# A change to a kernel

A Trainium2 kernel in raw Bass. Each change is traced through the code before it is run; then its result is given, and at the end why.

## The kernel

This version passes the check below. Parts that the changes do not touch are left out, as marked.

~~~python
from contextlib import ExitStack
from itertools import zip_longest
import numpy as np
import concourse.bass as bass
from concourse import mybir
ALU = mybir.AluOpType
ACT = mybir.ActivationFunctionType
AX_X = mybir.AxisListType.X
F32 = mybir.dt.float32
I32 = mybir.dt.int32
BF16 = mybir.dt.bfloat16
P = 128
B, SEQ, HS = 2, 1024, 128
H, D = 16, 8
BLK = 64
TT = SEQ // P
G = B * TT
E, F = 8, 512
# ... lines 19 to 34 stand in the diff
ROOT_STEPS = 3
NQ = 4
ROWS6 = 6 * D
ROWS9 = ROWS6 + 3
NSLOT = 6
Q_HI, Q_MID, Q_LO = (0, 1, 2), (3, 4), (5,)
K_HI, K_MID, K_LO = (0, 3, 5), (1, 4), (2,)
NR, NE = 2, 3
RING = 8
ALL, LOW, UPP = (0, P), (0, BLK), (BLK, P)
# ... lines 45 to 83 left out
        L.max_acts.append(dict(tiles=(j, j + 1), n=320, mms=[m for i in (0, 1) for m in turns(
            lambda off: window(j + i, off, 512 * i))]))
    L.max_acts.append(dict(tiles=(TT - 1,), n=256, mms=turns(lambda off: window(TT - 1, off, 0))))
# ... lines 87 to 94 left out
    first = [dict(n=512, mms=[(ALL, i * P, (t * P, P), (0, 1, 0, P)) for i, t in enumerate(range(4 * s, 4 * s + 4))])
             for s in range(2)]
# ... lines 97 to 133 left out
    first, final = {}, {}
# ... lines 135 to 148 left out
NORM_STEPS = [("RES", 0, 0), ("RES", 1, 1)] + [("SUM", (0, i), 2 + i) for i in range(TT // 2)] + [("ROOT", 0, 6)] + \
    [("SCALE", (0, i), 9 + i) for i in range(TT // 2)]
NORM_LATE = [("SCALE", (1, i), 2 * i) for i in range(TT // 2)] + [("FBO", 0, 9), ("FBO", 1, 11)]
# ... lines 152 to 158 stand in the diff
def between(steps, li, b, t0, pace=1.0):
    return [(t0 + pace * t, 9, kind, li, b, k) for kind, k, t in steps]
def plan(layers):
# ... lines 162 to 170 left out
    acts, exp_at, exp_end, i = [], [], [], 0
    for v in range(2 * UNITS):
        li, u = divmod(v, UNITS)
# ... lines 174 to 181 left out
        first = min(j for j, at in enumerate(beats) if at >= half + LEAD - 0.5)
# ... lines 183 to 185 left out
        for j, steps in enumerate(L.exp_acts):
# ... lines 187 to 200 left out
        li, u = divmod(v, UNITS)
# ... lines 202 to 209 left out
    acts += between(QKV_STEPS, 1, 1, exp_end[UNITS - 1] + 46, 2.4)
    acts += between(NORM_LATE, 1, 1, exp_end[UNITS - 1] + 130, 2)
# ... lines 212 to 223 stand in the diff
        kind, li, u, k = key
# ... lines 225 to 227 left out
        elif kind in BY_DVE or key[:3] == ("PJQ", 0, 0):
            dve[key] = len(dve)
        elif kind in BY_ACT:
            act[key] = len(act)
    return dve, act
def build(nc, x, Wq, bq, Wk, bk, Wv, bv, ln1_g, ln1_b, ln2_g, ln2_b, fwq, fbq, fwk, fbk, fwv, fbv, fwo, fbo,
          gate_w, gate_b, w1, b1, w2, b2, out):
    LAYERS = [mark_ends(block_layer()), mark_ends(full_layer())]
    ACTS = plan(LAYERS)
    DRING, ARING = ring_tables(ACTS, LAYERS)
    with ExitStack() as ctx:
        def sb(name, shape, dt=F32):
            return ctx.enter_context(nc.sbuf_tensor(name, shape, dt))
        def pb(name, shape, dt=F32):
            return ctx.enter_context(nc.psum_tensor(name, shape, dt))
        def sem(name):
            return ctx.enter_context(nc.semaphore(name))
        X = sb("X", [P, G, HS])
        X1 = sb("X1", [P, G, HS])
        CTX = sb("CTX", [P, TT, B, H * D])
        XT = sb("XT", [P, G * P])
        HN2 = sb("HN2", [P, G, ROW])
        VST = sb("VST", [P, TT, B, H * D])
        QS = sb("QS", [P, B, NSLOT, 2, SEQ], BF16)
        QKT = sb("QKT", [P, NQ, 2, SEQ], BF16)
        TQ = [sb(f"TQ{i}", [P, 512]) for i in range(4)]
# ... lines 254 to 258 left out
        WO = sb("WO", [P, GATED])
# ... lines 260 to 264 left out
        GC2 = sb("GC2", [P, 3])
# ... lines 266 to 270 left out
        B2S = sb("B2S", [3, E * HS], BF16)
        B1C = sb("B1C", [P, E * FC])
        PIDX = sb("PIDX", [P, 1])
        RATIO = sb("RATIO", [P, TT])
        IDF = sb("IDF", [P, P])
# ... lines 276 to 281 left out
        MT = [sb(f"MT{i}", [6 * TT, P], BF16) for i in range(2)]
        OS = sb("OS", [P, 512])
        RS = sb("RS", [P, 32])
        ST = sb("ST", [P, G, 6])
        MV = sb("MV", [P, G, 2])
        VE = sb("VE", [P, G])
        SD = sb("SD", [P, G])
        RD = sb("RD", [P, G])
# ... lines 290 to 293 left out
        LM = sb("LM", [P, TT])
# ... lines 295 to 347 stand in the diff
        s_ident = sem("s_ident"); s_init = sem("s_init"); s_const = sem("s_const"); s_rank = sem("s_rank")
        s_wt = sem("s_wt"); s_wready = sem("s_wready"); s_bscaled = sem("s_bscaled")
        s_dfill = sem("s_dfill"); s_dread = sem("s_dread"); s_afill = sem("s_afill"); s_aread = sem("s_aread")
# ... lines 351 to 354 left out
        s_av = sem("s_av"); s_oe = sem("s_oe"); s_rs = sem("s_rs")
        s_dve = sem("s_dve")
        s_var = sem("s_var"); s_stat = sem("s_stat"); s_norm = sem("s_norm")
# ... lines 358 to 372 stand in the diff
        LAST_MAX = [(len(L.max_acts) - 1, 1) for L in LAYERS]
        LAST_EXP = [(len(L.exp_steps) - 1, 0) for L in LAYERS]
        def before(per, v):
            return per[0] * min(v, UNITS) + per[1] * max(v - UNITS, 0)
# ... lines 377 to 383 left out
        def wait(eng, s, value):
            if value > 0:
                eng.wait_ge(s, value)
        def wait_out(eng, key):
            if key in DRING:
                eng.wait_ge(s_dread, DRING[key] + 1)
            else:
                eng.wait_ge(s_aread, ARING[key] + 1)
        def wait_filled(eng, key):
            if key in DRING:
                eng.wait_ge(s_dfill, DRING[key] + 1)
            else:
                eng.wait_ge(s_afill, ARING[key] + 1)
        def bank(key):
            return RB[DRING[key] % NR] if key in DRING else EX[ARING[key] % NE]
# ... lines 399 to 418 left out
        def _(sp):
# ... lines 420 to 440 left out
            for i, v in enumerate((ln2_g, ln2_b, fbo)):
                sp.dma_start(GC2[:, i:i + 1], v.unsqueeze(1)).then_inc(s_small, 16)
            for i, v in enumerate((ln1_g, ln1_b)):
# ... lines 444 to 455 stand in the diff
                    b = u // PAIRS
# ... lines 457 to 468 left out
                    for h, head in enumerate(heads_of(u)):
                        sp.dma_start(QKT[64 * h:64 * h + ROWS6, v % NQ, :, :].rearrange("r w t -> r (w t)"),
                                     QS[head * D:(head + 1) * D, b, :, :, :].rearrange("d s w t -> d (s w t)")
# ... lines 472 to 480 stand in the diff
                if kind == "MT":
                    wait_out(sp, (kind, li, u, k))
                    i, n = rows_of(v, k)[0], TT // (1 + li)
                    for h in range(2):
# ... lines 485 to 492 stand in the diff
                        sp.dma_start(B2S[i:i + 1, :], B2P[i][:]).then_inc(s_b2s, 16)
            for act_ in ACTS:
# ... lines 495 to 514 stand in the diff
            nc.gpsimd.memset(IDB[:], 0.0).then_inc(s_rank, 1)
# ... lines 516 to 538 left out
            for e in range(1, E):
                nc.gpsimd.memset(LESS[:, e, 0:e], float(P)).then_inc(s_less, 1)
# ... lines 541 to 550 stand in the diff
                    w, half = k
# ... lines 552 to 620 left out
                if kind == "SUMS":
                    pool.wait_ge(s_woe, 2 * u + k + 1)
                    g0 = u * TT + 4 * k
                    nc.gpsimd.tensor_tensor(HN2[:, g0:g0 + 4, HS:2 * HS], X[:, g0:g0 + 4, :], X1[:, g0:g0 + 4, :],
                                            ALU.add).then_inc(s_sums, 1)
                if kind == "SCAT":
# ... lines 627 to 637 stand in the diff
                        ins = nc.gpsimd.tensor_tensor(B2R[:].rearrange("p (e n) -> p e n", e=E),
# ... lines 639 to 642 left out
                    elif k == 2:
                        ins = nc.gpsimd.tensor_tensor(B2R[:], B2R[:], B2P[0][:], ALU.subtract)
                    elif k == 3:
                        ins = nc.gpsimd.tensor_copy(B2P[1][:], B2R[:])
                    else:
                        ins = nc.gpsimd.tensor_tensor(B2P[2][:], B2R[:], B2P[1][:], ALU.subtract)
# ... lines 649 to 663 left out
                if kind == "MS":
# ... lines 665 to 676 left out
                    nc.gpsimd.tensor_tensor(m[:, :, 2, :], r, m[:, :, 1, :], ALU.subtract).then_inc(s_split, 1)
            for act_ in ACTS:
# ... lines 679 to 690 stand in the diff
            nc.scalar.mul(WQKV[:, 0:HS], EX[2][:, 0:HS], SCALE).then_inc(s_wready, 1)
            nc.scalar.copy(WQKV[:, HS:3 * HS], EX[2][:, HS:3 * HS]).then_inc(s_wready, 1)
            scaled = [False]
            def do(kind, li, u, k):
# ... lines 695 to 728 left out
                if kind == "EXP":
                    j, h = k
                    for e in LAYERS[li].exp_acts[j]:
                        n = LAYERS[li].exp_steps[e]["n"]
                        at = before(NX, v) + e
                        if at >= RING:
                            old = at - RING
                            ov = old // NX[0] if old < UNITS * NX[0] else UNITS + (old - UNITS * NX[0]) // NX[1]
                            act.wait_ge(s_av, before(NAV, ov) + av_group_of(ov // UNITS, old - before(NX, ov)) + 1)
# ... lines 738 to 743 stand in the diff
                    (i, used), n = rows_of(v, k), 6 * TT // (1 + li)
                    wait(act, s_mrow[i], 32 * used)
                    nc.scalar.copy(MT[i][0:n, :], ps[:].bitcast(BF16)[0:n, 0:P]).then_inc(s_aread, 1)
                if kind == "SCALE" and (li, u) == (2, 1):
                    act.wait_ge(s_stat, 1)
                    for t in (2 * k[1], 2 * k[1] + 1):
                        g = u * TT + t
                        nc.scalar.activation(HN2[:, g, 0:HS], X[:, g, :], ACT.Identity, bias=NMR[:, t:t + 1],
                                             scale=RD[:, t:t + 1]).then_inc(s_norm, 1)
# ... lines 753 to 759 left out
                do(*act_)
# ... lines 761 to 784 stand in the diff
        def _(dve):
            chain = [0]
            def link(ins):
                chain[0] += 1
                ins.then_inc(s_dve, 1)
                dve.wait_ge(s_dve, chain[0])
            def step(ins):
                chain[0] += 1
                ins.then_inc(s_dve, 1)
# ... lines 794 to 799 left out
            def root_guess(v, y, t):
                link(nc.vector.tensor_scalar(t.bitcast(I32), v.bitcast(I32), 1, None, ALU.logical_shift_right))
                return nc.vector.tensor_scalar(y.bitcast(I32), t.bitcast(I32), -1.0, float(0x5f3759df), ALU.mult, ALU.add)
            def root(v, y, t):
                for _ in range(ROOT_STEPS):
                    link(nc.vector.scalar_tensor_tensor(t, y, -0.5, y, ALU.mult, ALU.mult))
                    link(nc.vector.tensor_tensor(t, t, v, ALU.mult))
                    link(nc.vector.scalar_tensor_tensor(y, t, 1.5, y, ALU.add, ALU.mult))
            def tiles_of(count, tl, s):
                link(nc.vector.tensor_tensor(CMP8[:], count.unsqueeze(2).broadcast_to([P, E, TT]),
                                             KC[:, 0:TT].unsqueeze(1).broadcast_to([P, E, TT]), ALU.is_gt))
                link(nc.vector.tensor_reduce(tl, CMP8[:], AX_X, ALU.add))
                link(nc.vector.tensor_tensor(CMP8[:], tl.unsqueeze(1).broadcast_to([P, E, E]), LESS[:], ALU.mult))
                link(nc.vector.tensor_reduce(s, CMP8[:], AX_X, ALU.add))
            def per_tile(x):
                return x.unsqueeze(1).broadcast_to([P, TT, E])
            def do(kind, li, u, k):
# ... lines 817 to 903 left out
                if kind == "ARG":
                    rank = per_tile(RANK[:])
# ... lines 906 to 912 stand in the diff
                    link(nc.vector.tensor_tensor(LG[:], LG[:], per_tile(GB[:]), ALU.add))
                    link(nc.vector.tensor_reduce(LM[:], LG[:], AX_X, ALU.max))
# ... lines 915 to 919 left out
                if kind == "CNT":
                    ps = bank((kind, li, u, k))
                    past = ps[:, 0:TT * E].rearrange("p (t e) -> p t e", e=E)
# ... lines 923 to 951 stand in the diff
                    if k == (0, 0):
# ... lines 953 to 959 left out
                if kind == "OT":
# ... lines 961 to 969 left out
                    nc.vector.tensor_tensor(CTX[:, :, b, 4 * p * D:4 * (p + 1) * D].rearrange("p t (r d) -> p t r d", d=D),
                                            cells[:, :, 0:D].rearrange("p (t r) d -> p t r d", r=4),
                                            RS[:].rearrange("p (t r) -> p t r", r=4).unsqueeze(3).broadcast_to([P, TT, 4, D]),
# ... lines 973 to 1022 stand in the diff
            pe.wait_ge(s_w, 16 * 3)
            for i in range(3):
                pe.transpose(EX[2][:, i * P:(i + 1) * P], WRAW[:, i, :], IDF[:]).then_inc(s_wt, 1)
            def claim(key):
                if key in DRING:
                    wait(pe, s_dread, DRING[key] - NR + 1)
                else:
                    wait(pe, s_aread, ARING[key] - NE + 1)
# ... lines 1031 to 1036 stand in the diff
                if n == 1:
                    return line[:, c0:c0 + width]
# ... lines 1039 to 1043 left out
            def do(kind, li, u, k):
# ... lines 1045 to 1113 left out
                if kind == "CNT":
# ... lines 1115 to 1117 left out
                    pe.matmul(ps[:, 0:n], TRI[:], oh, start=True, stop=False, skip_group_check=True)
                    for t in range(1, TT + 1):
# ... lines 1120 to 1125 stand in the diff
                    if k == 0:
# ... lines 1127 to 1188 left out
            for i, act_ in enumerate(ACTS):
# ... lines 1190 to 1195 left out
                else:
# ... lines 1197 to 1243 stand in the diff
_NAMES = ['L0_attn_' + n for n in _INS] + ['L0_ffn_' + n for n in _FFN]
def kernel(**inputs):
# ... lines 1246 to 1251 left out
    for name in _NAMES:
        a = _np.ascontiguousarray(inputs[name])
        arrays[f"in_{name}_dram"] = a
        args.append(nc.dram_tensor(f"in_{name}_dram", a.shape, _mybir.dt.from_np(a.dtype), kind="ExternalInput").ap())
# ... lines 1256 to 1259 left out
~~~

## The check

Each version is built for the chip and then run in the instruction-level simulator with its race detector on. The run must end, and the outputs must be finite and agree with the reference within bounds. A version can fail by a data race, a semaphore race, a deadlock, NaN or inf, wrong values, a read of memory that it has not written, or a refusal by the build. The simulator fills memory that was never written with NaN and refuses most reads of bytes that still belong to an earlier tile.

## Change 1, to the kernel above

~~~diff
--- before.py
+++ after.py
@@ -19,16 +19,16 @@
 FC = F // P
 PAIRS = H // 2
 UNITS = B * PAIRS
-SLOTS = G + E - 1
+SB = TT + E - 1
+SLOTS = B * SB
 ROW = 2 * HS + 1
 GATED = HS + E
-NHT, NYB, NYT = 4, 3, 12
-STAGED = 13
-CHUNKS = [(i, min(i + 4, SLOTS)) for i in range(0, SLOTS, 4)]
-SUM_CHUNKS = [(i, min(i + 8, SLOTS)) for i in range(0, SLOTS, 8)]
-NORM_GROUPS = [(0, 4), (4, 8), (8, 12), (12, 16), (16, 20), (20, 22), (22, 23)]
-W2_AT = F
-WEXP = F + FC * HS
+NHT, NYB = 4, 6
+CHUNKS = [(i, min(i + 4, SB)) for i in range(0, SB, 4)]
+SUM_CHUNKS = [(0, 8), (8, SB)]
+NORM_GROUPS = ([(0, 4), (4, 8), (8, 12), (12, SB)], [(0, 4), (4, 8), (8, 11), (11, 13), (13, SB)])
+NW0, NW1 = 6, 8
+ROUTED = 4
 FAR = 4096
 SCALE = float(np.float32(1.0 / np.sqrt(D)))
 EPS = 1e-5
@@ -152,7 +152,20 @@
 POST_STEPS = [("CT", 0, 0), ("CT", 1, 2), ("WO", 0, 4), ("WO", 1, 6)] + \
     [("SUM", (0, i), 8 + i) for i in range(TT // 2)] + [("ROOT", 0, 12)] + \
     [("SCALE", (0, i), 17 + i) for i in range(TT // 2)] + [("SUMS", 0, 15), ("SUMS", 1, 16)]
-ROUTE_STEPS = [("ARG", 0, 0), ("CNT", 0, 4), ("SCAT", 0, 6)]
+ROUTE_STEPS = [("ARG", 0, 0), ("CNT", 0, 4), ("SCAT", 0, 6), ("EJ", 0, 7)]
+def last_steps():
+    steps = [("XG", 0, 0), ("CT", 1, 0), ("CT", 1, 1), ("UP", 0, 0), ("WO", 1, 0), ("WO", 1, 1)]
+    steps += [("SUM", 1, (0, i)) for i in range(TT // 2)] + [("ROOT", 1, 0), ("SUMS", 1, 0), ("SUMS", 1, 1)]
+    for n in range(1, SB + 1):
+        if n < SB:
+            if n % 4 == 0:
+                steps.append(("XG", 0, n // 4))
+            steps.append(("UP", 0, n))
+        if n == ROUTED:
+            steps += [("ARG", 1, 0)] + [("SCALE", 1, (0, i)) for i in range(TT // 2)] + \
+                [("CNT", 1, 0), ("SCAT", 1, 0), ("EJ", 1, 0)]
+        steps.append(("DN", 0, n - 1))
+    return steps
 UNIT_LEN = (9.0, 19.2)
 LEAD = 7.0
 START = 17.0
@@ -212,12 +225,11 @@
     acts += between(POST_STEPS, 2, 0, exp_end[UNITS + PAIRS - 1] + 4, 1.5)
     acts += between(ROUTE_STEPS, 2, 0, max_at[2 * UNITS] + 1.5)
     acts += [(max_at[UNITS + 2] + 10 + 4 * i, 9, "B2", 2, 0, i) for i in range(6)]
-    acts += between(POST_STEPS, 2, 1, exp_end[2 * UNITS - 1] + 100, 1)
-    acts += between(ROUTE_STEPS, 2, 1, exp_end[2 * UNITS - 1] + 130, 1)
+    acts += [(exp_end[2 * UNITS - 1] + 100 + i, 9, kind, 2, u, k) for i, (kind, u, k) in enumerate(last_steps())]
     acts.sort(key=lambda a: a[:2])
     return [a[2:] for a in acts]
 BY_DVE = ("MAX", "OT", "PJV", "WO", "FOLD", "CNT")
-BY_ACT = ("MT", "XT", "CT", "PJQ")
+BY_ACT = ("MT", "XT", "CT", "PJQ", "XG", "UP", "DN")
 def ring_tables(acts, layers):
     dve, act = {}, {}
     for key in acts:
@@ -295,53 +307,46 @@
         OH = sb("OH", [P, TT + 1, E], BF16)
         RANK = sb("RANK", [P, E])
         PREF = sb("PREF", [P, TT, E])
-        PAST = sb("PAST", [P, TT, E])
         CMP8 = sb("CMP8", [P, E, E])
         LESS = sb("LESS", [P, E, E])
         TL = [sb(f"TL{i}", [P, E]) for i in range(B)]
         S128 = [sb(f"S128{i}", [P, E]) for i in range(B)]
-        HOLE = sb("HOLE", [P, E])
-        FILL = sb("FILL", [P, E])
-        FRESH = sb("FRESH", [P, E])
-        OVER = sb("OVER", [P, E])
-        ENDS = sb("ENDS", [P, 2 * E])
+        ENDS = sb("ENDS", [P, E])
         POSF = sb("POSF", [P, G])
         POS = sb("POS", [P, G], mybir.dt.uint32)
-        EJF = sb("EJF", [P, SLOTS])
-        EJT = sb("EJT", [P, SLOTS])
+        EJF = sb("EJF", [P, SB])
         EJ = sb("EJ", [P, SLOTS], mybir.dt.int32)
         B1S = sb("B1S", [P, SLOTS, FC])
-        JC = sb("JC", [P, SLOTS])
+        JC = sb("JC", [P, G])
         KC = sb("KC", [P, G])
         TRI = sb("TRI", [P, P], BF16)
         ONESB = sb("ONESB", [P, P], BF16)
         ONES = sb("ONES", [P, P])
         ZERO = sb("ZERO", [P, ROW])
-        free = QS[:].rearrange("p b s w t -> p (b s w t)").bitcast(F32)
-        WA = free[:, 0:E * WEXP].rearrange("p (e w) -> p e w", e=E)
-        RSB = free[:, E * WEXP:E * WEXP + SLOTS * (HS + 1)].rearrange("p (s n) -> p s n", n=HS + 1)
-        XSB = QKT[:].rearrange("p i w t -> p (i w t)").bitcast(F32)[:, 0:SLOTS * HS].rearrange("p (s n) -> p s n", n=HS)
+        split = [QS[:, i].rearrange("p s w t -> p (s w t)").bitcast(F32) for i in range(B)]
         work = PR[:].rearrange("p a h q -> p (a h q)")
-        XST = work[:, 0:SLOTS * P]
-        o = SLOTS * P
-        HT = [work[:, o + i * F:o + (i + 1) * F] for i in range(NHT)]
-        o += NHT * F
-        YT = [work[:, o + i * HS:o + (i + 1) * HS] for i in range(NYT)]
-        o += NYT * HS
-        CMP = work[:, o:o + SLOTS * 2 * E].rearrange("p (s e) -> p s e", e=2 * E)
-        o += SLOTS * 2 * E
-        OHJ = work[:, o:o + SLOTS * E].rearrange("p (s e) -> p s e", e=E)
-        o += SLOTS * E
-        B1X = work[:, o:o + SLOTS * FC * E].rearrange("p (s c e) -> p s c e", c=FC, e=E)
-        homes = [VST[:].rearrange("p t b c -> p (t b c)"), CTX[:].rearrange("p t b c -> p (t b c)"), XT[:],
-                 X1[:].rearrange("p g c -> p (g c)"), X[:].rearrange("p g c -> p (g c)")]
-        W1S = ([t[:] for t in TQ] + [w[:, i * F:(i + 1) * F] for w in homes for i in range(4)])[:SLOTS]
+        units = QKT[:].rearrange("p i w t -> p (i w t)").bitcast(F32)
+        n_sorted, n_sums = SB * HS, SB * (HS + 1)
+        WA = split[0][:, 0:E * F].rearrange("p (e w) -> p e w", e=E)
+        W1S = [[split[0][:, (E + i) * F:(E + i + 1) * F] for i in range(4)] + [TQ[2][:], TQ[3][:]],
+               [work[:, i * F:(i + 1) * F] for i in range(NW1)]]
+        W1_PLACES = W1S[1] + [W1S[0][(n + 1) % NW0] for n in range(NW1, NW1 + NW0)] + W1S[1][:SB - NW1 - NW0]
+        XSB = [t[:, 0:n_sorted].rearrange("p (s n) -> p s n", n=HS) for t in (split[1], units)]
+        RSB = [t[:, n_sorted:n_sorted + n_sums].rearrange("p (s n) -> p s n", n=HS + 1) for t in (split[1], units)]
+        XST = [split[1][:, n_sorted + n_sums:2 * n_sorted + n_sums], work[:, NW1 * F:NW1 * F + n_sorted]]
+        o = NW1 * F + n_sorted
+        YT = [X[:, t, :] for t in range(TT)] + [CTX[:, t, 0, :] for t in range(TT)][:SB - TT] + \
+            [work[:, o + t * HS:o + (t + 1) * HS] for t in range(SB)]
+        HT = [t[:, i * F:(i + 1) * F] for t in (X1[:, 0:TT, :].rearrange("p g c -> p (g c)"), XT[:]) for i in range(2)]
+        B1X = TQ[0][:, 0:SB * FC * E].rearrange("p (s c e) -> p s c e", c=FC, e=E)
+        CMP = TQ[1][:, 0:SB * E].rearrange("p (s e) -> p s e", e=E)
+        OHJ = TQ[1][:, P:P + SB * E].rearrange("p (s e) -> p s e", e=E)
         IDS = sb("IDS", [P, SLOTS], mybir.dt.uint32)
         XS = nc.dram_tensor("sorted_rows", (SLOTS * P, ROW), F32).ap()
         EX = [pb(f"EX{i}", [P, 512]) for i in range(NE)]
         RB = [pb(f"RB{i}", [P, 1024]) for i in range(NR)]
         PO = pb("PO", [P, 512])
-        YB = [EX[i][:, 0:HS] for i in range(NYB)]
+        YB = [EX[i % NE][:, i // NE * HS:(i // NE + 1) * HS] for i in range(NYB)]
         TB = [RB[i][:, k * 512:(k + 1) * 512] for i in range(NR) for k in range(2)]
         s_x = [sem(f"s_x{b}") for b in range(B)]; s_w = sem("s_w"); s_b = sem("s_b"); s_b0 = sem("s_b0")
         s_ones = sem("s_ones"); s_small = sem("s_small")
@@ -358,15 +363,14 @@
         s_res = sem("s_res"); s_newton = sem("s_newton")
         s_woe = sem("s_woe"); s_oh = sem("s_oh"); s_xt = sem("s_xt"); s_xte = sem("s_xte")
         s_pos = sem("s_pos"); s_zero = sem("s_zero"); s_zeroed = sem("s_zeroed")
-        s_tri = sem("s_tri"); s_jc = sem("s_jc"); s_we = sem("s_we"); s_scat = sem("s_scat")
+        s_tri = sem("s_tri"); s_jc = sem("s_jc"); s_we = sem("s_we"); s_scat = [sem(f"s_scat{i}") for i in range(B)]
         s_gate = sem("s_gate"); s_fold = sem("s_fold"); s_rows = sem("s_rows"); s_ratio = sem("s_ratio")
         s_fbo = sem("s_fbo"); s_sums = sem("s_sums"); s_b2 = sem("s_b2"); s_b2r = sem("s_b2r"); s_b2s = sem("s_b2s"); s_less = sem("s_less")
-        s_xs = [sem(f"s_xs{i}") for i in range(len(CHUNKS))]
-        s_rsb = [sem(f"s_rsb{i}") for i in range(len(SUM_CHUNKS))]
-        s_ej = sem("s_ej"); s_wc = sem("s_wc"); s_wc1 = sem("s_wc1"); s_b1 = sem("s_b1"); s_h = sem("s_h"); s_hte = sem("s_hte"); s_ids = sem("s_ids")
-        s_y = sem("s_y"); s_ye = sem("s_ye")
-        s_back = [sem(f"s_back{i}") for i in range(NYT)]
-        s_fin = sem("s_fin")
+        s_xs = [[sem(f"s_xs{i}_{j}") for j in range(len(CHUNKS))] for i in range(B)]
+        s_rsb = [[sem(f"s_rsb{i}_{j}") for j in range(len(SUM_CHUNKS))] for i in range(B)]
+        s_w1 = [[sem(f"s_w1{i}_{j}") for j in range(SB)] for i in range(B)]
+        s_ej = sem("s_ej"); s_b1 = sem("s_b1"); s_h = sem("s_h"); s_hte = sem("s_hte"); s_ids = sem("s_ids")
+        s_y = sem("s_y"); s_ye = sem("s_ye"); s_fin = sem("s_fin"); s_back = sem("s_back")
         NX = [len(L.exp_steps) for L in LAYERS]
         NAV = [len(L.av_groups) for L in LAYERS]
         NKD = [len(L.kinds) for L in LAYERS]
@@ -444,12 +448,21 @@
                 sp.dma_start(GC[:, i:i + 1], v.unsqueeze(1)).then_inc(s_small, 16)
             sp.dma_start(B1R[:], b1.rearrange("e (c f) -> (e c) f", f=P)).then_inc(s_small, 16)
             sp.dma_start(B2R[:], b2.rearrange("e n -> (e n)").unsqueeze(0)).then_inc(s_b2r, 16)
-            def load_expert(e, first):
-                if first:
-                    sp.dma_start(WA[:, e, 0:F], w1[e]).then_inc(s_we, 16)
-                else:
-                    sp.dma_start(WA[:, e, W2_AT:WEXP].rearrange("p (c n) -> p c n", c=FC),
-                                 w2[e].rearrange("(c f) n -> f c n", c=FC)).then_inc(s_we, 16)
+            def load_second(e):
+                sp.dma_start(WA[:, e, :].rearrange("p (c n) -> p c n", c=FC),
+                             w2[e].rearrange("(c f) n -> f c n", c=FC)).then_inc(s_we, 16)
+            def load_first(b, n, place):
+                e = sp.value_load(EJ[0:1, b * SB + n:b * SB + n + 1], min_val=0, max_val=E - 1)
+                sp.dma_start(place, w1[bass.ds(e, 1), :, :].rearrange("o k f -> (o k) f")).then_inc(s_w1[b][n], 16)
+            def load_sorted(b):
+                r0 = b * SB
+                for i, (c0, c1) in enumerate(CHUNKS):
+                    sp.dma_start(XSB[b][:, c0:c1, :], XS[(r0 + c0) * P:(r0 + c1) * P, 0:HS]
+                                 .rearrange("(s p) n -> p s n", p=P)).then_inc(s_xs[b][i], 16)
+                    if i % 2:
+                        c0, c1 = SUM_CHUNKS[i // 2]
+                        sp.dma_start(RSB[b][:, c0:c1, :], XS[(r0 + c0) * P:(r0 + c1) * P, HS:ROW]
+                                     .rearrange("(s p) n -> p s n", p=P)).then_inc(s_rsb[b][i // 2], 16)
             def do(kind, li, u, k):
                 v = UNITS * li + u
                 if kind == "LOAD":
@@ -472,9 +485,10 @@
                                      ).then_inc(s_load[v % NQ], 16)
                     if v >= 2 * UNITS - 6:
                         sp.wait_ge(s_load[NQ - 1], 32 * (UNITS + PAIRS) // NQ)
-                        load_expert(v - (2 * UNITS - 6), True)
-                    if 2 <= v - UNITS < 2 + len(CHUNKS):
-                        c0, c1 = CHUNKS[v - UNITS - 2]
+                        load_second(v - (2 * UNITS - 6))
+                    if 2 <= v - UNITS < 2 + B * len(CHUNKS):
+                        i, j = divmod(v - UNITS - 2, len(CHUNKS))
+                        c0, c1 = (i * SB + c for c in CHUNKS[j])
                         sp.wait_ge(s_zero, 1)
                         sp.dma_start(XS[c0 * P:c1 * P, :].rearrange("(s p) n -> p s n", p=P),
                                      ZERO[:].unsqueeze(1).broadcast_to([P, c1 - c0, ROW])).then_inc(s_zeroed, 16)
@@ -485,8 +499,8 @@
                         row = 64 * h + ROWS6
                         sp.dma_start(QKT[row:row + 3, v % NQ, 0, n * k * P:n * (k + 1) * P].rearrange("s (t q) -> s t q", t=n),
                                      MT[i][h * 3 * n:(h + 1) * 3 * n, :]).then_inc(s_mrow[i], 16)
-                    if 2 * UNITS - 7 <= v < 2 * UNITS - 1 and k == 1:
-                        load_expert(v - (2 * UNITS - 7), False)
+                    if 2 * UNITS - 3 <= v < 2 * UNITS - 1 and k == 1:
+                        load_second(6 + v - (2 * UNITS - 3))
                 if kind == "B2" and k == 5:
                     sp.wait_ge(s_b2, 5)
                     for i in range(3):
@@ -495,20 +509,29 @@
                 do(*act_)
             for i in range(NQ):
                 sp.wait_ge(s_load[i], 32 * (2 * UNITS // NQ))
+            sp.wait_ge(s_split4, 5 * 4 * 3)
+            sp.wait_ge(s_ej, 1)
+            for n in range(NW0):
+                load_first(0, n, W1S[0][n])
+            sp.wait_ge(s_scat[0], 16 * TT)
+            load_sorted(0)
+            for n in range(NW0, SB):
+                wait_filled(sp, ("UP", 2, 0, n - NW0))
+                load_first(0, n, W1S[0][n % NW0])
+            sp.wait_ge(s_av, before(NAV, 2 * UNITS))
+            sp.wait_ge(s_ej, 2)
+            for n in range(NW1):
+                load_first(1, n, W1S[1][n])
+            sp.wait_ge(s_scat[1], 16 * TT)
             wait_filled(sp, ("EXP", 1, UNITS - 1, LAST_EXP[1]))
-            for e in range(6, E):
-                load_expert(e, True)
-                load_expert(e, False)
-            sp.wait_ge(s_scat, 16 * G)
-            for i, (c0, c1) in enumerate(CHUNKS):
-                sp.dma_start(XSB[:, c0:c1, :],
-                             XS[c0 * P:c1 * P, 0:HS].rearrange("(s p) n -> p s n", p=P)).then_inc(s_xs[i], 16)
-                if i % 2:
-                    c0, c1 = SUM_CHUNKS[i // 2]
-                    sp.dma_start(RSB[:, c0:c1, :],
-                                 XS[c0 * P:c1 * P, HS:ROW].rearrange("(s p) n -> p s n", p=P)).then_inc(s_rsb[i // 2], 16)
-            for i in range(NYT):
-                sp.wait_ge(s_back[i], 16 * len(range(i, SLOTS, NYT)))
+            load_sorted(1)
+            for n in range(NW1, SB):
+                if n < NW1 + NW0:
+                    wait_filled(sp, ("UP", 2, 0, n + 1))
+                else:
+                    sp.wait_ge(s_h, n - NW1 - NW0 + 1)
+                load_first(1, n, W1_PLACES[n])
+            sp.wait_ge(s_back, 16 * SLOTS)
         @block.gpsimd
         def _(pool):
             nc.gpsimd.memset(IDF[:], 0.0).then_inc(s_rank, 1)
@@ -541,10 +564,10 @@
             pool.wait_ge(s_tri, 3)
             nc.gpsimd.affine_select(out=TRI[:], in_=TRI[:], compare_op=ALU.is_gt, fill=0.0, base=0,
                                     pattern=[[1, P]], channel_multiplier=-1).then_inc(s_tri, 1)
-            for j in range(SLOTS):
+            for j in range(G):
                 nc.gpsimd.memset(JC[:, j:j + 1], float(j)).then_inc(s_jc, 1)
-            pool.wait_ge(s_jc, SLOTS)
-            nc.gpsimd.tensor_scalar(KC[:], JC[:, 0:G], float(P), None, ALU.mult).then_inc(s_jc, 1)
+            pool.wait_ge(s_jc, G)
+            nc.gpsimd.tensor_scalar(KC[:], JC[:], float(P), None, ALU.mult).then_inc(s_jc, 1)
             def do(kind, li, u, k):
                 v = UNITS * li + u
                 if kind == "PJQ" and (li, u) == (0, 0):
@@ -627,11 +650,11 @@
                     pool.wait_ge(s_rows, 3)
                     pool.wait_ge(s_sums, 2 * (u + 1))
                     pool.wait_ge(s_norm, TT * (5 + u))
-                    pool.wait_ge(s_zeroed, 16 * len(CHUNKS))
+                    pool.wait_ge(s_zeroed, 16 * B * len(CHUNKS))
                     pool.wait_ge(s_pos, u + 1)
                     for g in range(u * TT, (u + 1) * TT):
                         pool.indirect_dma_start(out=XS, out_offset=bass.IndirectOffsetOnAxis(ap=POS[:, g:g + 1], axis=0),
-                                                in_=HN2[:, g, :], in_offset=None).then_inc(s_scat, 16)
+                                                in_=HN2[:, g, :], in_offset=None).then_inc(s_scat[u], 16)
                 if kind == "B2" and k < 5:
                     if k == 0:
                         pool.wait_ge(s_b2r, 16)
@@ -679,12 +702,13 @@
                 do(*act_)
             rows = out.rearrange("b s c -> (b s) c")
             for n in range(SLOTS):
-                if n % 8 == 0:
-                    pool.wait_ge(s_ids, n // 8 + 1)
+                i, j = divmod(n, SB)
+                if j % 8 == 0:
+                    pool.wait_ge(s_ids, 2 * i + j // 8 + 1)
                 pool.wait_ge(s_fin, n + 1)
                 pool.indirect_dma_start(out=rows, out_offset=bass.IndirectOffsetOnAxis(ap=IDS[:, n:n + 1], axis=0),
-                                        in_=YT[n % NYT], in_offset=None, bounds_check=B * SEQ - 1,
-                                        oob_is_err=False).then_inc(s_back[n % NYT], 16)
+                                        in_=YT[n], in_offset=None, bounds_check=B * SEQ - 1,
+                                        oob_is_err=False).then_inc(s_back, 16)
         @block.scalar
         def _(act):
             act.wait_ge(s_wt, 3)
@@ -738,6 +762,30 @@
                         key = (kind, li, u, (e, h))
                         wait_filled(act, key)
                         nc.scalar.activation(PR[:, at % RING, h, 0:n], bank(key)[:, 0:n], ACT.Exp).then_inc(s_aread, 1)
+                if kind == "XG":
+                    c0, c1 = CHUNKS[k]
+                    ps = bank((kind, li, u, k))
+                    wait_filled(act, (kind, li, u, k))
+                    nc.scalar.activation(XST[0][:, c0 * P:c1 * P], ps[:, 0:(c1 - c0) * P], ACT.Identity,
+                                         bias=GC2[:, 1:2], scale=GC2[:, 0:1]).then_inc(s_aread, 1)
+                if kind == "UP":
+                    ps = bank((kind, li, u, k))
+                    if k == 0:
+                        act.wait_ge(s_b1, 1)
+                        act.wait_ge(s_sums, 2)
+                        act.wait_ge(s_norm, TT * 5)
+                        wait_filled(act, ("WO", 2, 0, 1))
+                    if k >= NHT:
+                        wait_filled(act, ("DN", li, u, k - NHT))
+                    wait_filled(act, (kind, li, u, k))
+                    for f in range(FC):
+                        ins = nc.scalar.activation(HT[k % NHT][:, f * P:(f + 1) * P], ps[:, f * P:(f + 1) * P], ACT.Relu,
+                                                   bias=B1S[:, k, f:f + 1])
+                    ins.then_inc(s_aread, 1)
+                if kind == "DN":
+                    ps = bank((kind, li, u, k))
+                    wait_filled(act, (kind, li, u, k))
+                    nc.scalar.copy(YT[k], ps[:, 0:HS]).then_inc(s_aread, 1)
                 if kind == "MT":
                     ps = bank((kind, li, u, k))
                     wait_filled(act, (kind, li, u, k))
@@ -761,24 +809,19 @@
             def sorted_columns(q):
                 c0, c1 = CHUNKS[q]
                 act.wait_ge(s_xt, q + 1)
-                nc.scalar.activation(XST[:, c0 * P:c1 * P], PO[:, 0:(c1 - c0) * P], ACT.Identity,
+                nc.scalar.activation(XST[1][:, c0 * P:c1 * P], PO[:, 0:(c1 - c0) * P], ACT.Identity,
                                      bias=GC2[:, 1:2], scale=GC2[:, 0:1]).then_inc(s_xte, 1)
-            act.wait_ge(s_we, 16 * 2 * E)
-            act.wait_ge(s_ej, 1)
-            wait_out(act, ("WO", 2, 1, 1))
-            act.wait_ge(s_sums, 2 * B)
-            act.wait_ge(s_norm, TT * 6)
-            for n in range(STAGED):
-                e = act.value_load(EJ[0:1, n:n + 1], min_val=0, max_val=E - 1)
-                nc.scalar.copy(W1S[n].unsqueeze(1), WA[:, bass.ds(e, 1), 0:F]).then_inc(s_wc, 1)
             sorted_columns(0)
-            act.wait_ge(s_b1, 1)
-            for n in range(SLOTS):
+            act.wait_ge(s_b1, 2)
+            for n in range(SB):
                 act.wait_ge(s_h, n + 1)
-                wait(act, s_y, n - NHT + 1)
+                if n < NHT:
+                    wait_filled(act, ("DN", 2, 0, SB + n - NHT))
+                else:
+                    act.wait_ge(s_y, n - NHT + 1)
                 for f in range(FC):
-                    nc.scalar.activation(HT[n % NHT][:, f * P:(f + 1) * P], TB[n % NHT][:, f * P:(f + 1) * P], ACT.Relu,
-                                         bias=B1S[:, n, f:f + 1]).then_inc(s_hte, 1)
+                    nc.scalar.activation(HT[(SB + n) % NHT][:, f * P:(f + 1) * P], TB[n % NHT][:, f * P:(f + 1) * P],
+                                         ACT.Relu, bias=B1S[:, SB + n, f:f + 1]).then_inc(s_hte, 1)
                 if n % 4 == 0 and n // 4 + 1 < len(CHUNKS):
                     sorted_columns(n // 4 + 1)
         @block.vector
@@ -906,7 +949,7 @@
                     if u == 0:
                         dve.wait_ge(s_newton, 4 * ROOT_STEPS * 3)
                         dve.wait_ge(s_less, E)
-                        dve.wait_ge(s_jc, SLOTS + 1)
+                        dve.wait_ge(s_jc, G + 1)
                     wait_out(dve, ("WO", li, u, 1))
                     link(nc.vector.tensor_tensor(LG[:], ZL[:, u * TT:(u + 1) * TT, :],
                                                  RD[:, 0:TT].unsqueeze(2).broadcast_to([P, TT, E]), ALU.mult))
@@ -923,29 +966,30 @@
                     count = ps[:, TT * E:(TT + 1) * E]
                     tl, s = TL[u][:], S128[u][:]
                     wait_filled(dve, (kind, li, u, k))
-                    if u == 0:
-                        tiles_of(count, tl, s)
-                        step(nc.vector.tensor_tensor(FILL[:], s, count, ALU.add))
-                        step(nc.vector.scalar_tensor_tensor(HOLE[:], tl, float(P), count, ALU.mult, ALU.subtract))
-                        nc.vector.tensor_tensor(PREF[:], past, per_tile(s), ALU.add).then_inc(s_dread, 1)
-                        link(nc.vector.scalar_tensor_tensor(ENDS[:, 0:E], s, 1.0 / P, tl, ALU.mult, ALU.add))
-                        wait_out(dve, (kind, li, u, k))
-                    else:
-                        link(nc.vector.tensor_tensor(OVER[:], count, HOLE[:], ALU.subtract))
-                        step(nc.vector.tensor_tensor(PAST[:], past, per_tile(HOLE[:]), ALU.is_ge))
-                        nc.vector.tensor_tensor(PREF[:], past, per_tile(FILL[:]), ALU.add).then_inc(s_dread, 1)
-                        tiles_of(OVER[:], tl, s)
-                        wait_out(dve, (kind, li, u, k))
-                        link(nc.vector.tensor_tensor(FRESH[:], FRESH[:], s, ALU.add))
-                        link(nc.vector.tensor_tensor(PAST[:], PAST[:], per_tile(FRESH[:]), ALU.mult))
-                        link(nc.vector.tensor_tensor(PREF[:], PREF[:], PAST[:], ALU.add))
+                    tiles_of(count, tl, s)
+                    nc.vector.scalar_tensor_tensor(PREF[:], past, float(u * SB * P), per_tile(s), ALU.add,
+                                                   ALU.add).then_inc(s_dread, 1)
+                    wait_out(dve, (kind, li, u, k))
                     link(nc.vector.tensor_tensor(PREF[:], PREF[:], OH[:, 0:TT, :], ALU.mult))
                     link(nc.vector.tensor_reduce(POSF[:, u * TT:(u + 1) * TT], PREF[:], AX_X, ALU.add))
                     nc.vector.tensor_copy(POS[:, u * TT:(u + 1) * TT], POSF[:, u * TT:(u + 1) * TT]).then_inc(s_pos, 1)
+                if kind == "EJ":
+                    n0, n1 = u * SB, (u + 1) * SB
                     if u == 0:
-                        link(nc.vector.scalar_tensor_tensor(FRESH[:], ENDS[:, E - 1:E].broadcast_to([P, E]), float(P),
-                                                            HOLE[:], ALU.mult, ALU.subtract))
-                        link(nc.vector.tensor_tensor(FRESH[:], FRESH[:], FILL[:], ALU.subtract))
+                        dve.wait_ge(s_split4, 5 * 4 * 3)
+                    link(nc.vector.scalar_tensor_tensor(ENDS[:], S128[u][:], 1.0 / P, TL[u][:], ALU.mult, ALU.add))
+                    link(nc.vector.tensor_tensor(CMP, ENDS[:].unsqueeze(1).broadcast_to([P, SB, E]),
+                                                 JC[:, 0:SB].unsqueeze(2).broadcast_to([P, SB, E]), ALU.is_le))
+                    link(nc.vector.tensor_reduce(EJF[:], CMP, AX_X, ALU.add))
+                    link(nc.vector.tensor_scalar(EJF[:], EJF[:], float(E - 1), None, ALU.min))
+                    nc.vector.tensor_copy(EJ[:, n0:n1], EJF[:]).then_inc(s_ej, 1)
+                    link(nc.vector.tensor_tensor(OHJ, EJF[:].unsqueeze(2).broadcast_to([P, SB, E]),
+                                                 JC[:, 0:E].unsqueeze(1).broadcast_to([P, SB, E]), ALU.is_equal))
+                    link(nc.vector.tensor_tensor(B1X, OHJ.unsqueeze(2).broadcast_to([P, SB, FC, E]),
+                                                 B1C[:].rearrange("p (e c) -> p c e", e=E).unsqueeze(1)
+                                                 .broadcast_to([P, SB, FC, E]), ALU.mult))
+                    nc.vector.tensor_reduce(B1S[:, n0:n1, :], B1X, AX_X, ALU.add).then_inc(s_b1, 1)
+                    dve.wait_ge(s_b1, u + 1)
                 if kind == "MAX":
                     m, h = k
                     st = LAYERS[li].max_acts[m]
@@ -973,50 +1017,32 @@
                                             ALU.mult).then_inc(s_dread, 1)
             for act_ in ACTS:
                 do(*act_)
-            link(nc.vector.scalar_tensor_tensor(ENDS[:, E:2 * E], S128[1][:], 1.0 / P, TL[1][:], ALU.mult, ALU.add))
-            link(nc.vector.tensor_scalar(ENDS[:, E:2 * E], ENDS[:, E:2 * E], ENDS[:, E - 1:E], None, ALU.add))
-            link(nc.vector.tensor_tensor(CMP, ENDS[:].unsqueeze(1).broadcast_to([P, SLOTS, 2 * E]),
-                                         JC[:].unsqueeze(2).broadcast_to([P, SLOTS, 2 * E]), ALU.is_le))
-            link(nc.vector.tensor_reduce(EJF[:], CMP, AX_X, ALU.add))
-            link(nc.vector.tensor_scalar(EJT[:], EJF[:], float(E), float(-E), ALU.is_ge, ALU.mult))
-            link(nc.vector.tensor_tensor(EJF[:], EJF[:], EJT[:], ALU.add))
-            link(nc.vector.tensor_scalar(EJF[:], EJF[:], float(E - 1), None, ALU.min))
-            nc.vector.tensor_copy(EJ[:], EJF[:]).then_inc(s_ej, 1)
-            link(nc.vector.tensor_tensor(OHJ, EJF[:].unsqueeze(2).broadcast_to([P, SLOTS, E]),
-                                         JC[:, 0:E].unsqueeze(1).broadcast_to([P, SLOTS, E]), ALU.is_equal))
-            link(nc.vector.tensor_tensor(B1X, OHJ.unsqueeze(2).broadcast_to([P, SLOTS, FC, E]),
-                                         B1C[:].rearrange("p (e c) -> p c e", e=E).unsqueeze(1)
-                                         .broadcast_to([P, SLOTS, FC, E]), ALU.mult))
-            nc.vector.tensor_reduce(B1S[:], B1X, AX_X, ALU.add).then_inc(s_b1, 1)
-            dve.wait_ge(s_ej, 1)
-            dve.wait_ge(s_we, 16 * 2 * E)
-            dve.wait_ge(s_sums, 2 * B)
-            dve.wait_ge(s_norm, TT * 6)
-            for n in range(STAGED, SLOTS):
-                e = dve.value_load(EJ[0:1, n:n + 1], min_val=0, max_val=E - 1)
-                nc.vector.tensor_copy(W1S[n].unsqueeze(1), WA[:, bass.ds(e, 1), 0:F]).then_inc(s_wc1, 1)
-            for g0, g1 in NORM_GROUPS:
-                for n in range(g0, g1):
-                    yt = YT[n % NYT]
-                    wait(dve, s_back[n % NYT], 16 * (n // NYT))
-                    if n % 8 == 0:
-                        c0, c1 = SUM_CHUNKS[n // 8]
-                        dve.wait_ge(s_rsb[n // 8], 16)
-                        nc.vector.tensor_scalar(IDS[:, c0:c1], RSB[:, c0:c1, HS], float(FAR), None,
-                                                ALU.add).then_inc(s_ids, 1)
-                    dve.wait_ge(s_y, n + 1)
-                    nc.vector.tensor_tensor(yt, YB[n % NYB], RSB[:, n, 0:HS], ALU.add).then_inc(s_ye, 1)
-                    dve.wait_ge(s_ye, n + 1)
-                    link(nc.vector.bn_stats(ST[:, n % G, :], yt))
-                    link(nc.vector.bn_aggr(MV[:, n % G, :], ST[:, n % G, :]))
-                w = slice(g0 % G, g0 % G + g1 - g0)
-                link(nc.vector.tensor_scalar(VE[:, w], MV[:, w, 1], EPS, None, ALU.add))
-                link(root_guess(VE[:, w], RD[:, w], SD[:, w]))
-                root(VE[:, w], RD[:, w], SD[:, w])
-                for n in range(g0, g1):
-                    yt, i = YT[n % NYT], n % G
-                    nc.vector.tensor_scalar(yt, yt, MV[:, i, 0:1], RD[:, i:i + 1],
-                                            ALU.subtract, ALU.mult).then_inc(s_fin, 1)
+            for i in range(B):
+                for g0, g1 in NORM_GROUPS[i]:
+                    for n in range(g0, g1):
+                        yt = YT[i * SB + n]
+                        if n % 8 == 0:
+                            c0, c1 = SUM_CHUNKS[n // 8]
+                            dve.wait_ge(s_rsb[i][n // 8], 16)
+                            nc.vector.tensor_scalar(IDS[:, i * SB + c0:i * SB + c1], RSB[i][:, c0:c1, HS], float(FAR), None,
+                                                    ALU.add).then_inc(s_ids, 1)
+                        if i == 0:
+                            wait_out(dve, ("DN", 2, 0, n))
+                            link(nc.vector.tensor_tensor(yt, yt, RSB[0][:, n, 0:HS], ALU.add))
+                        else:
+                            dve.wait_ge(s_y, n + 1)
+                            nc.vector.tensor_tensor(yt, YB[n % NYB], RSB[1][:, n, 0:HS], ALU.add).then_inc(s_ye, 1)
+                            dve.wait_ge(s_ye, n + 1)
+                        link(nc.vector.bn_stats(ST[:, n, :], yt))
+                        link(nc.vector.bn_aggr(MV[:, n, :], ST[:, n, :]))
+                    w = slice(g0, g1)
+                    link(nc.vector.tensor_scalar(VE[:, w], MV[:, w, 1], EPS, None, ALU.add))
+                    link(root_guess(VE[:, w], RD[:, w], SD[:, w]))
+                    root(VE[:, w], RD[:, w], SD[:, w])
+                    for n in range(g0, g1):
+                        yt = YT[i * SB + n]
+                        nc.vector.tensor_scalar(yt, yt, MV[:, n, 0:1], RD[:, n:n + 1],
+                                                ALU.subtract, ALU.mult).then_inc(s_fin, 1)
         @block.tensor
         def _(pe):
             pe.wait_ge(s_ident, 2)
@@ -1031,6 +1057,13 @@
                 return bank(key)
             def filling(key):
                 return s_dfill if key in DRING else s_afill
+            expert = []
+            def second(y, h, e):
+                for f in range(FC):
+                    pe.matmul(y, h[:, f * P:(f + 1) * P], WA[:, bass.ds(e, 1), f * HS:(f + 1) * HS],
+                              start=(f == 0), stop=False)
+                return pe.matmul(y, ONESB[0:3, :], B2S[:].rearrange("r (e n) -> r e n", e=E)[:, bass.ds(e, 1), :],
+                                 start=False, stop=True)
             def columns(v, h, w, rows, of):
                 c0, n, apart, width = of
                 line = QKT[64 * h:64 * h + rows, v % NQ, w, :]
@@ -1120,6 +1153,31 @@
                         ins = pe.matmul(ps[:, t * E:n], ONESB[:], oh[:, 0:n - t * E], start=False, stop=t == TT,
                                         skip_group_check=True)
                     ins.then_inc(s_dfill, 1)
+                if kind == "XG":
+                    c0, c1 = CHUNKS[k]
+                    pe.wait_ge(s_xs[u][k], 16)
+                    ps = claim((kind, li, u, k))
+                    for t in range(c0, c1):
+                        ins = pe.transpose(ps[:, (t - c0) * P:(t - c0 + 1) * P], XSB[u][:, t, :], IDF[:])
+                    ins.then_inc(s_afill, 1)
+                if kind == "UP":
+                    if k == 0:
+                        pe.wait_ge(s_ej, 1)
+                    expert.append(pe.value_load(EJ[0:1, k:k + 1], min_val=0, max_val=E - 1))
+                    wait_out(pe, ("XG", li, u, k // 4))
+                    pe.wait_ge(s_w1[u][k], 16)
+                    ps = claim((kind, li, u, k))
+                    for f in range(FC):
+                        ins = pe.matmul(ps[:, f * P:(f + 1) * P], W1S[0][k % NW0][:, f * P:(f + 1) * P],
+                                        XST[0][:, k * P:(k + 1) * P], start=True, stop=True)
+                    ins.then_inc(s_afill, 1)
+                if kind == "DN":
+                    if k == 0:
+                        pe.wait_ge(s_we, 16 * E)
+                        pe.wait_ge(s_b2s, 16 * 3)
+                    wait_out(pe, ("UP", li, u, k))
+                    ps = claim((kind, li, u, k))
+                    second(ps[:, 0:HS], HT[k % NHT], expert[k]).then_inc(s_afill, 1)
                 if kind == "AV":
                     L = LAYERS[li]
                     gr = L.av_groups[k]
@@ -1197,47 +1255,37 @@
                     do(*act_)
             def columns_of(q):
                 c0, c1 = CHUNKS[q]
-                pe.wait_ge(s_xs[q], 16)
+                pe.wait_ge(s_xs[1][q], 16)
                 wait(pe, s_xte, q)
                 for t in range(c0, c1):
-                    ins = pe.transpose(PO[:, (t - c0) * P:(t - c0 + 1) * P], XSB[:, t, :], IDF[:])
+                    ins = pe.transpose(PO[:, (t - c0) * P:(t - c0 + 1) * P], XSB[1][:, t, :], IDF[:])
                 ins.then_inc(s_xt, 1)
             def up(n):
                 pe.wait_ge(s_xte, n // 4 + 1)
-                if n < STAGED:
-                    pe.wait_ge(s_wc, n + 1)
-                else:
-                    pe.wait_ge(s_wc1, n - STAGED + 1)
+                pe.wait_ge(s_w1[1][n], 16)
                 wait(pe, s_hte, (n - NHT + 1) * FC)
                 for f in range(FC):
-                    ins = pe.matmul(TB[n % NHT][:, f * P:(f + 1) * P], W1S[n][:, f * P:(f + 1) * P],
-                                    XST[:, n * P:(n + 1) * P], start=True, stop=True)
+                    ins = pe.matmul(TB[n % NHT][:, f * P:(f + 1) * P], W1_PLACES[n][:, f * P:(f + 1) * P],
+                                    XST[1][:, n * P:(n + 1) * P], start=True, stop=True)
                 ins.then_inc(s_h, 1)
-            def down(n, e):
+            def down(n):
+                if n == 0:
+                    pe.wait_ge(s_aread, len(ARING))
                 pe.wait_ge(s_hte, (n + 1) * FC)
                 wait(pe, s_ye, n - NYB + 1)
-                for f in range(FC):
-                    pe.matmul(YB[n % NYB], HT[n % NHT][:, f * P:(f + 1) * P],
-                              WA[:, bass.ds(e, 1), W2_AT + f * HS:W2_AT + (f + 1) * HS],
-                              start=(f == 0), stop=False)
-                pe.matmul(YB[n % NYB], ONESB[0:3, :], B2S[:].rearrange("r (e n) -> r e n", e=E)[:, bass.ds(e, 1), :],
-                          start=False, stop=True).then_inc(s_y, 1)
-            pe.wait_ge(s_aread, len(ARING))
+                second(YB[n % NYB], HT[(SB + n) % NHT], expert[SB + n]).then_inc(s_y, 1)
             pe.wait_ge(s_dread, len(DRING))
             pe.wait_ge(s_oe, UNITS)
-            pe.wait_ge(s_we, 16 * 2 * E)
-            pe.wait_ge(s_ej, 1)
-            pe.wait_ge(s_b2s, 16 * 3)
+            pe.wait_ge(s_ej, 2)
             columns_of(0)
-            expert = []
-            for n in range(SLOTS + 2):
-                if n < SLOTS:
-                    expert.append(pe.value_load(EJ[0:1, n:n + 1], min_val=0, max_val=E - 1))
+            for n in range(SB + 2):
+                if n < SB:
+                    expert.append(pe.value_load(EJ[0:1, SB + n:SB + n + 1], min_val=0, max_val=E - 1))
                     up(n)
                     if n % 4 == 1 and n // 4 + 1 < len(CHUNKS):
                         columns_of(n // 4 + 1)
                 if n > 1:
-                    down(n - 2, expert[n - 2])
+                    down(n - 2)
 _INS = ['hidden_states', 'Wq', 'bq', 'Wk', 'bk', 'Wv', 'bv']
 _FFN = ['ln1_g', 'ln1_b', 'ln2_g', 'ln2_b', 'wq', 'bq', 'wk', 'bk', 'wv', 'bv', 'wo', 'bo', 'gate_w', 'gate_b',
         'w1', 'b1', 'w2', 'b2']
~~~

### Trace

1. The hunks in order:
   - Constants: `SB`=15, `SLOTS`=30, `NYB`=6, `NW0`=6, `NW1`=8, `ROUTED`=4, new chunk lists.
   - Schedule: `last_steps()` mixes batch 0's experts (XG, UP, DN) with batch 1's CT/WO/SUM/ROOT/SUMS/ARG/SCALE/CNT/SCAT/EJ; XG, UP, DN join the ACT ring.
   - Buffers: WA, W1S, XSB, RSB, XST, HT, YT, B1X, CMP, OHJ move inside QS, PR, QKT, TQ, X, X1, XT, CTX; YB becomes six quarter-banks of EX.
   - Semaphores: `s_scat`, `s_xs`, `s_rsb` per batch, `s_w1` per slot, `s_back` single.
   - SP: w1 fetched by `value_load`, split zeroing and sorting. Pool: JC has 16 columns, tail indices change. ACT: three new kinds and a new tail. DVE: CNT, EJ, tail. PE: three new kinds and a new tail.

2. Sizes. QS is 2·6·2·1024 bf16, so each `split[i]` is 6144 fp32. `split[0]` holds WA 4096 plus 4·512, exactly 6144. `split[1]` holds 1920+1935+1920 = 5775. `units` is 4096 and holds 3855. `work` ends at 4096+1920+1920 = 7936; the old layout ended at 7816, and PR's shape line is left out. RING=8, two heads and columns of up to 512 give 8192. B1X is 480 of 512; OHJ ends at 248. All indices fit.

3. Does early w2 overwrite a live QS? `load_second(v - 26)` runs for v=26..31 after `s_load[3]` reaches 192, and experts 6 and 7 follow at v=29, 30. Eight increments meet `pe.wait_ge(s_we, 16 * E)`. The old code wrote `QS[:,0]` from the same moments, and the destination stays below 4096. The slot-reuse wait in LOAD is left out. The w1 places and `split[1]` are filled only after SP's loop over all of `s_load`.

4. Batch 0 w1 slots. n=0..5 go at once after `s_ej`≥1; n=6 waits UP 0, n=14 waits UP 8, and slot 14%6=2 was last read by UP 8. Batch 1: n=0..7 go to PR after all AVs (`s_av`). n=8 uses W1S[0][3] and waits UP 9, that slot's last reader; n=11 uses slot 0 and waits UP 12; n=13 uses slot 2 and waits UP 14; n=14 uses W1S[1][0] and waits `s_h`≥1, its reader up(0). Every reuse follows the last reader. TQ2 and TQ3 rest on `s_split4`≥60, whose increments are left out.

5. Routing. Tile counts sum to at most 15 per batch, so `past + s + u*1920` stays below 3840. SCAT waits 16·8 on `s_zeroed`, and v=18..25 gives eight zeroings. Empty rows give id 4096, which `bounds_check` drops. `load_sorted(0)` can overlap batch 1's scatter, but the rows are disjoint (0..1919 against 1920 on). CNT's operation has one PSUM input, as the engine allows. `JC[:, 0:15]` lies within 16, and both printed waits became `G` and `G + 1`.

6. Does the interleaving deadlock? PE at XG 0 needs SP's sorted load, which needs EJ 0 and SCAT 0, both earlier in the list. UP k≥6 needs a load released by UP k-6. SP stops on UP 8, and nothing that EJ 1 or SCAT 1 needs comes from SP by then. ACT's UP k≥4 waits DN k-4, earlier on PE. DN k follows UP k+1 on both queues. No cycle.

7. Overwrites of live data. UP 0 on ACT waits `s_sums`≥2, `s_norm`≥40 and WO 2,0,1 filled. That closes X, X1 and CTX for batch 0. HT 2 and 3 sit in XT; UP 2 comes after WO 2,1,1 in PE's order, and its fill wait closes even batch 1's reads of XT.

8. The removed `dve.wait_ge(s_norm, TT * 6)` guarded RD, which batch 1's SCALE reads on ACT while DVE's tail rewrites it. Does anything replace it? The first group is n=0..3 and waits `wait_out(dve, ("DN", 2, 0, 3))`. At n=4 the list puts SCALE before DN 3, so on ACT all eight SCALE activations precede that copy. The Trainium skill states ScalarE is strict FIFO, so the wait covers them. RD is closed by `ROUTED` = 4.

9. ACT's UP puts an increment only on its fourth activation; the same FIFO carries the first three. EJF is rewritten in EJ 1 after EJ 0's copy and several linked operations on the same queue, plus `s_b1`.

10. Tail HT: n=0 uses index 15%4=3 and waits DN 11, its last reader; n=3 uses 18%4=2 and waits DN 14; n=4 waits `s_y`≥1. TB: up(4) waits `s_hte`≥4. `columns_of(1)` at n=1 waits `s_xte`≥1, and ACT follows after its n=0. `IDS` counts are 1, 2, 3, 4 on both sides. `expert[SB + n]` indexes 15..29 of one list. PE now makes 30 `value_load`s against 23; the register limit is not shown.

11. YB. YB[0] and YB[3] share bank EX0, at columns 0..127 and 128..255. `wait(pe, s_ye, n - NYB + 1)` lets down(3) write with no DVE read finished. Can PE write EX0 while DVE reads YB[0]? No semaphore forbids it: DVE's add for n=0 waits `s_y`≥1. The bytes are disjoint, and the groups run one after another, so a `start` clearing the bank's bits loses no data. The Trainium skill's PSUM page says same-bank access at one time by two engines raises a collision, whatever the columns.

12. Timing for step 11. If DVE keeps up, it reads YB[n] during down(n+1), another bank. If PE is held by `s_ye`, down(6) begins when add 0 ends, while DVE runs `bn_stats` in SBUF and next reads EX1. Overlap needs a phase difference of exactly three steps, possible only while DVE catches up. So the hazard is not closed by a wait, only made unlikely by pace.

13. Remaining waits: `s_back` totals 16·30 and is awaited only at its full count; `s_scat[u]` likewise; `s_w1` has one DMA each. YB's first use waits all of `s_aread`, so EX is evacuated; TB and PO wait `s_dread` and `s_oe`.

14. Weighing: buffers, counts and order close, and the dropped RD guard is replaced by DN 3. The riskiest new access is down(n+3) beside DVE's read of YB[n] in one EX bank; the bytes differ, their reuse is held by `s_ye`, and simultaneous access looks unlikely at the engines' pace. The forecast is a pass, with a bank conflict as the chief alternative.

Verdict before the run: it passes the check (chance of passing: 66 in 100).

### Result

The version failed with a data race.

~~~text
PsumBankConflict: PSUM bank conflict (core 0): PE WRITE(EX0) and the earlier DVE READ(EX0) both use PSUM bank 0, partitions 0-31, and nothing orders them: the earlier instruction is DVE instruction #749 and engine PE is only synchronized with DVE instructions through #637.
Prior Instruction I-6164 : DVE TensorTensor wait:S[s_y]>=1 out=[dt.float32@PR_set+6016:[[8192, 128], [1, 128]]] in=[dt.float32@EX0_set:[[512, 128], [1, 128]], dt.float32@QKT_set+1920:[[4096, 128], [1, 128]]] op=AluOpType.add  update:S[s_ye]++1
Current Instruction I-15326 :  PE Matmult out=[dt.float32@EX0_set+128:[[512, 128], [1, 128]]] in=[dt.float32@QS_set:R[PE_tmp_15324][[12288, 128], [1, 128]], dt.float32@XT_set:[[2048, 128], [1, 128]]] start_tensor_calc=True stop_tensor_calc=False tile_size=(128, 128) tile_position=(0, 0) 
~~~

## Trying a fix

Step 11 found this fault. DVE #749 is the add for n=0 reading `YB[0]`. The PE matmul at EX0 column 128 opens `down(3)`, whose wait on `s_ye` is for at least -2, hence skipped. A repair must tie each EX bank's next write to its previous read, three slots back.

~~~diff
--- before.py
+++ after.py
@@ -1273,5 +1273,5 @@
                     pe.wait_ge(s_aread, len(ARING))
                 pe.wait_ge(s_hte, (n + 1) * FC)
-                wait(pe, s_ye, n - NYB + 1)
+                wait(pe, s_ye, n - NE + 1)
                 second(YB[n % NYB], HT[(SB + n) % NHT], expert[SB + n]).then_inc(s_y, 1)
             pe.wait_ge(s_dread, len(DRING))
~~~

`down(3)` now waits `s_ye`≥1, and each later slot waits for the add three slots back, the last read of its EX bank. The opposite order is held by `s_y`. DVE's add for n needs only `s_y`≥n+1 and the sorted sums, which SP loads before its late w1 waits, so no cycle appears. The bytes of `YB` stay protected too. What remains is a second fault later in batch 1's tail, which the stopped run never reached; the counts there close. Chance of passing: 88 in 100.

The patched version passed the check.

The run confirms that the added order at `down(n)` clears the conflict and hides no second fault from this check; the patched version was not run on a chip. It cures the fault. It gives up the depth of six: no write goes more than three slots ahead of the adds, so `NYB` at 3 would serve equally. The forecast's "needs only" is false: DVE first finishes batch 0's adds, which wait on `("DN", 2, 0, n)`.

## Why change 1 failed

The rule is in the Trainium skill's PSUM page: two engines that access one bank and quadrant at the same time collide whatever the columns, and there the error is raised and the read mostly returns wrong data (not run on a chip). Before the change `YB = [EX[i][:, 0:HS] for i in range(NYB)]` gave each of three buffers its own bank, so the same wait covered the bank's last reader.

The trace in hindsight. Step 11 found the exact pair and wrote that no semaphore forbids it. It also cited the rule that decides the case. Step 12 then discounted this as "only made unlikely by pace", and step 14 forecast a pass. Step 14's statement that the order closes is false: step 11 had left this pair without one.

What was assumed without support is that timing matters to the check. Its race detector reports accesses that nothing orders, without regard to when they run; a missing order was therefore already the finding.

The pace argument was weak as well. `down(0)` to `down(5)` had no effective `s_ye` wait, while DVE reaches batch 1's adds only after all of batch 0's normalisation, so PE can run ahead. Putting n=3 into `n - NYB + 1` shows the missing order before any run; the patched version puts `NE` there.

To carry over. When a change packs several rotating PSUM buffers into the same bank and quadrants, check that a wait orders every two accesses there by different engines, not only those to the same columns; here each TensorE write has to wait for the read of the buffer that was used before it in that bank. Where no wait gives that order, count it as the fault however unlikely the timing looks.
